# A change to a kernel

A Trainium2 kernel in raw Bass. Each change is traced through the code before it is run; then its result is given, and at the end why.

## The inputs

From the reference program:

~~~python
kernel_name = 'mk_macaron_d2_jaxref_r8_782ae7'
~~~

The reference program's inputs, by name, type and shape:

~~~text
L0_attn_hidden_states: float32 [1, 1024, 256]
L0_attn_Wq: float32 [256, 256]
L0_attn_Wk: float32 [256, 256]
L0_attn_Wv: float32 [256, 256]
L0_attn_Wo: float32 [256, 256]
L0_attn_learnable_bias: float32 [32, 128]
L0_attn_softmax_offset: float32 [32]
L0_ffn_gate_cp: float32 [2033]
L0_ffn_up_cp: float32 [2033]
L0_ffn_down_cp: float32 [2033]
L1_attn_w_q: float32 [256, 2048]
L1_attn_w_kv: float32 [256, 1024]
L1_attn_w_dense: float32 [2048, 256]
L1_ffn_w_gate_up: float32 [2048, 256]
L1_ffn_w_proj: float32 [256, 1024]
~~~

## The kernel

This version passes the check below. Parts that the changes do not touch are left out, as marked.

~~~python
import struct
from contextlib import ExitStack
import numpy as np
import concourse.bass as bass
from concourse import mybir
F32 = mybir.dt.float32
F32R = mybir.dt.float32r
BF16 = mybir.dt.bfloat16
F16 = mybir.dt.float16
U8 = mybir.dt.uint8
U32 = mybir.dt.uint32
ALU = mybir.AluOpType
ACT = mybir.ActivationFunctionType
AX_X = mybir.AxisListType.X
P = 128
S = 1024
D = 256
TB = S // P
KT = D // P
HALF = 512
# ... lines 21 to 30 left out
GH = 4
NG = H0 // GH
QK_ROWS = 72
ROWS = 96
STRIP_ROWS = 32
SEQ = 3 * BAND
STRIP = SEQ - STRIP_ROWS
# ... lines 38 to 58 left out
def shape_constants():
# ... lines 60 to 76 left out
    hi = round12(basis)
    lo = round12(basis - hi)
# ... lines 79 to 82 left out
    half = D0 // 2
# ... lines 84 to 100 left out
def build(nc, a):
    ctx = ExitStack()
    with ctx:
        def sem(name):
            return ctx.enter_context(nc.semaphore(name))
# ... lines 106 to 115 left out
        with ExitStack() as named:
            bank = [named.enter_context(nc.psum_tensor(f"bank{i}", [P, HALF], F32))[:, :] for i in range(8)]
        pair = [ctx.enter_context(nc.psum_tensor(f"pair{i}", [P, 2 * HALF], F32)) for i in range(4)]
        keep = Zone(16512)
        X = keep("X", [P, TB, D], F32)
# ... lines 121 to 126 left out
        identb = keep("identb", [P, P], BF16)
        flipb = keep("flipb", [ROWS, STRIP_ROWS], BF16)
# ... lines 129 to 159 left out
        sqa = z("sqa", [P, S], F32)
        OT = z("OT", [P, KT, S], F32)
# ... lines 162 to 164 left out
        QN = 1024
# ... lines 166 to 169 left out
        gcR = z("gcR", [ROWS, 3, NCHUNK], F32R)
        assert z.at <= zone_f
        z = Zone(zone_q)
        btab = z("btab", [ROWS, 2 * P], F32)
        btabR = z("btabR", [ROWS, 2 * P], F32R)
        mask_in = z("mask_in", [P, NCHUNK // 4], U32)
        mask_dn = z("mask_dn", [P, NCHUNK // 4], U32)
        assert z.at <= 229344
        flip = z("flip", [ROWS, STRIP_ROWS], F32)
        NSEQ, LSEQ = H0 + GH, SEQ - 1
        seq = z("seq", [NSEQ, SEQ], F32)
        seq_r = z("seq_r", [NSEQ, SEQ], F32)
        seqb = z("seqb", [NSEQ, 3, SEQ], BF16)
# ... lines 183 to 189 stand in the diff
        QT0 = z("QT0", [P, GH, S], BF16)
        zone_v = z.at
        V32 = z("V32", [P, 2, TB, GH, 32], F32)
        WOA = z("WOA", [P, 2, KT, D], F32R)
        MX = z("MX", [P, NG, TB, GH, 3], F32)
        assert z.at <= zone_f
        V9 = z("V9", [P, TB, H0, D0], F32)
        stripS = z("stripS", [P, GH, HALF], F32)
        stripT = z("stripT", [ROWS, 2, GH, STRIP], BF16)
        M3 = z("M3", [P, TB, GH, 3], BF16)
        mt = [z(f"mt{i}", [P, TB, GH], F32) for i in range(3)]
        EO = z("EO", [P, 2, TB, GH], F32)
        DEN = z("DEN", [P, TB, GH], F32)
        REC = z("REC", [P, TB, GH], F32)
        offb = z("offb", [P, H0], F32)
# ... lines 205 to 211 left out
        q_lo = z("q_lo", [P, QN], BF16)
# ... lines 213 to 217 left out
        q_dram = nc.dram_tensor("q_dram", (6, P, QN), BF16, kind="Internal").ap()
# ... lines 219 to 224 left out
        QT2 = z("QT2", [P, 2, GH, S], BF16)
        assert z.at <= ln_zone + 16384
        wa_raw = Zone(zone_z)("wa_raw", [P, KT, 4 * D], F32)
        z = Zone(zone_kt + 2 * GH * S)
        WQK = z("WQK", [P, 2, KT, 2, D], F32R)
        WV = z("WV", [P, 2, KT, D], F32R)
        assert z.at <= zone_kt + 6 * GH * S
        rope = Zone(zone_v)("rope", [P, 2, S], F32)
        qk_dram = nc.dram_tensor("qk_dram", (2, 3, D0, H0, S), BF16, kind="Internal").ap()
        def queries(g):
            return QT2[:, g % 3 - 1, :, :] if g % 3 else QT0[:, :, :]
# ... lines 236 to 263 left out
        m_in = [sem(f"m_in{i}") for i in range(2)]
# ... lines 265 to 271 left out
        QUANT_BANKS = [6, 7, 0, 1, 2, 3]
        QUANT_OPS = 8
# ... lines 274 to 276 left out
        PIECES = [(0, slice(0, NCHUNK // 2)), (1, slice(0, NCHUNK // 2)), (0, slice(NCHUNK // 2, NCHUNK)), (1, slice(NCHUNK // 2, NCHUNK)),
                  (2, slice(0, NCHUNK))]
# ... lines 279 to 288 left out
        def count_chunks(pieces):
            return max(CHUNKS.index(p) for p in pieces) + 1
        PASSES2 = ((0, 0), (0, 1))
        TILES1 = []
        for ib in range(TB):
            j0 = max(0, (ib + 1) * P - HALF)
            TILES1.append((ib, 0, j0, (ib + 1) * P - j0))
            for c, j in enumerate(range(0, j0, HALF)):
                TILES1.append((ib, c + 1, j, min(HALF, j0 - j)))
# ... lines 298 to 307 stand in the diff
            half, jb = UNITS2[u]
            i0 = max(HALF * half, P * jb)
            return i0, HALF * (half + 1) - i0
        def score_tiles(u):
            i0, ni = unit_columns(u)
# ... lines 313 to 327 stand in the diff
        def band_of(u):
            i0, ni = unit_columns(u)
            at = i0 - P * UNITS2[u][1]
            return min(2 * P - at, ni), at
# ... lines 332 to 343 stand in the diff
        RING += [("o", NG - 1, 1)]
# ... lines 345 to 352 stand in the diff
            if i < 0:
                eng.wait_ge(s["s1_max"], GH * N1)
            else:
                kind, n, h = RING[i]
                if kind == "s":
                    eng.wait_ge(s["s1_max"], n + 1)
                elif kind == "m":
                    eng.wait_ge(s["m_ev"], 2 * n + h + 1)
# ... lines 361 to 364 left out
        def unit_pair(u):
            return pair[(2, 3, 0, 1)[u]]
# ... lines 367 to 371 left out
        KV = [(kind, 2 * j + half if kind == "k" else 4 * half + j) for half in range(2) for kind in "kv" for j in range(4)]
        Q_FIRST = 14
        def kv_bank(t):
            return bank[(4 if t < 8 else 0) + t % 4]
        def kv_part(t, part):
            kind, i = KV[t]
            return KH1[:, part, i // 2, HALF * (i % 2):HALF * (i % 2 + 1)] if kind == "k" else VH1[:, part, i, :]
# ... lines 379 to 388 left out
        def q_at(n):
            if n == -1:
                return [(0, 0), (0, 1)]
            return [(n // TB + 1, Q_AT.index(n % TB))] if n % TB in Q_AT and n < STEPS - TB else []
# ... lines 393 to 414 left out
        def _(sp):
# ... lines 416 to 429 left out
            for rows, src in ((slice(0, H0), bc), (slice(H0, NSEQ), a["band_rows"][0:GH])):
                sp.dma_start(seq[rows, 0:2 * P], src[:, P - 1, :]).then_inc(s["seq_in"], 16)
                sp.dma_start(seq[rows, 2 * P:LSEQ], src[:, 0, P + 1:2 * P]).then_inc(s["seq_in"], 16)
# ... lines 433 to 438 left out
            off = a["off"]
            sp.dma_start(offb[:, :], bass.AP(off.tensor, off.offset, [[0, P], [1, H0]])).then_inc(s["off_in"], 16)
            def strip_first(v):
                if v >= 2 * GH:
                    sp.wait_ge(s["s1_max"], head_done(v // GH - 1, v % GH))
                sp.dma_start(stripS[:, v % GH, HALF - 2 * P:HALF], a["band_rows"][v]).then_inc(strip_s[v % GH], 16)
            def strips_second(g):
                if g == 0:
                    sp.wait_ge(s["seq_out"], 16)
                if g == 1:
                    sp.wait_ge(s["s1_max"], GH * N1)
# ... lines 450 to 452 left out
            def strips(row, buf, done):
                for q in range(3):
                    src = bass.AP(seq_dram.tensor, seq_dram.offset + SEQ * (NSEQ * q + row), [[1, STRIP_ROWS], [SEQ, GH], [1, STRIP]])
                    sp.dma_start(stripT[STRIP_ROWS * q:STRIP_ROWS * (q + 1), buf, :, :], src).then_inc(done, 16)
# ... lines 457 to 460 left out
            def load_heads(g, cols, done):
                heads = slice(GH * g, GH * (g + 1))
                to_q = queries(g)
                for r in range(3):
                    src = qk_dram[1, :, :, heads, cols].rearrange("a j h t -> (a j) h t")
                    sp.dma_start(KT3[24 * r:24 * (r + 1), g % 3, :, cols], src).then_inc(done, 16)
                    n = D0 * (3 - r)
                    src = qk_dram[0, r:3, :, heads, cols].rearrange("a j h t -> (a j) h t")
                    sp.dma_start(to_q[24 * r:24 * r + n, :, cols], src).then_inc(done, 16)
                    if r:
                        src = qk_dram[0, 0:r, :, heads, cols].rearrange("a j h t -> (a j) h t")
                        sp.dma_start(to_q[24 * r + n:24 * (r + 1), :, cols], src).then_inc(done, 16)
            def load_group(g):
# ... lines 474 to 479 left out
                load_heads(g, slice(0, S), qk_in[g % 3])
            def quant_load(c):
                if c < 4:
                    src = a["w_gu"][4 * P * c:4 * P * (c + 1), :].rearrange("(b p) d -> p b d", p=P)
                    sp.dma_start(q_raw[:, :].rearrange("p (b d) -> p b d", b=4), src).then_inc(s["quant_in"], 16)
                else:
                    sp.dma_start(q_raw[:, :], a["w_pj"][P * (c - 4):P * (c - 3), :]).then_inc(s["quant_in"], 16)
            def quant_turns(g):
                if g < 6:
                    if g:
                        sp.wait_ge(s["q_signs"], g)
                    quant_load(g)
                if g == 7:
                    sp.wait_ge(s["q_out"], 16 * 6)
# ... lines 494 to 501 stand in the diff
                strip_first(GH + h)
            sp.wait_ge(s["pads"], 2)
            for half in range(2):
                for q, done in enumerate(("p_hi", "p_mid")):
                    for u in (2 * half, 2 * half + 1):
                        sp.wait_ge(s[done], u + 1)
                        write_part(u, q)
                for u, done, n in (((0, "p_lo_d", 1), (1, "p_lo_d", 2)), ((2, "p_lo", 1), (3, "p_lo_d", 3)))[half]:
                    sp.wait_ge(s[done], n)
# ... lines 511 to 534 stand in the diff
                    sp.wait_ge(s["w1_lo"], c - 1)
                src = [a["w_dense"][0:8 * P, :].rearrange("(e p) n -> p e n", p=P), a["w_dense"][8 * P:16 * P, :].rearrange("(e p) n -> p e n", p=P),
                       a["w_kv"].rearrange("(k p) n -> p k n", p=P), a["w_q"][0:P, :], a["w_q"][P:2 * P, :]][c]
                dst = w_raw[:, c % 2, :]
                if c == 2:
                    dst = dst.rearrange("p (k n) -> p k n", k=2)
                elif c < 2:
                    dst = dst.rearrange("p (e n) -> p e n", e=8)
                sp.dma_start(dst, src).then_inc(raw_in[c % 2], 16)
            ov = a["out"][0].rearrange("(t p) d -> p t d", p=P)
            for tb in range(TB):
                sp.wait_ge(s["x_new"], 5 * TB + tb + 1)
                sp.dma_start(ov[:, tb, :], X[:, tb, :]).then_inc(s["out"], 16)
            sp.wait_ge(s["out"], 16 * TB)
        @block.gpsimd
        def _(pool):
# ... lines 551 to 586 left out
            def quantise(c):
# ... lines 588 to 593 left out
                pool.tensor_scalar(q_s[:, :], q_sum[:, :], 1.0 / QG, QMIN, ALU.mult, ALU.max).then_inc(s["q_ops"], 1)
                pool.wait_ge(s["q_ops"], b + 1)
                pool.tensor_scalar(q_t[:, :], q_s[:, :], 257.0 / 512.0, None, ALU.mult).then_inc(s["q_ops"], 1)
                pool.wait_ge(s["q_ops"], b + 2)
                pool.tensor_tensor(groups(q_hi), groups(q_abs), wide(q_t[:, :]), ALU.subtract).then_inc(s["q_ops"], 1)
                pool.wait_ge(s["q_ops"], b + 3)
                if c:
                    pool.wait_ge(s["q_out"], 16 * c)
                pool.tensor_scalar(q_lo[:, :], q_hi[:, :], 0.0, None, ALU.is_gt).then_inc(s["q_ops"], 1)
                pool.wait_ge(s["q_ops"], b + 4)
                pool.tensor_tensor(groups(q_hi), groups(q_lo), wide(q_s[:, :]), ALU.mult).then_inc(s["q_ops"], 1)
                pool.wait_ge(s["q_ops"], b + 5)
                pool.tensor_tensor(q_lo[:, :], q_hi[:, :], q_abs[:, :], ALU.subtract).then_inc(s["q_ops"], 1)
                pool.wait_ge(s["q_ops"], b + 6)
                pool.wait_ge(s["m_ops"], M_OPS * (2 * c + 5))
                pool.tensor_tensor(q_hi[:, :], q_abs[:, :], q_lo[:, :], ALU.add).then_inc(s["q_ops"], 1)
                pool.wait_ge(s["q_ops"], b + 7)
                pool.wait_ge(s["q_signs"], c + 1)
                pool.tensor_tensor(q_lo[:, :], q_hi[:, :], q_sign[:, :], ALU.mult).then_inc(s["q_ops"], 1)
                pool.wait_ge(s["q_ops"], b + 8)
            def pad_rows(g):
                pool.memset(KT3[64:P, g, :, :].bitcast(F32), TWO_ONES).then_inc(s["pads"], 1)
                pool.memset(queries(g)[64:P, :, :].bitcast(F32), 0.0).then_inc(s["pads"], 1)
# ... lines 617 to 619 left out
            pool.memset(MX[:, :, :, :, :], LOWEST).then_inc(s["pool_cst"], 1)
# ... lines 621 to 662 left out
        def _(act):
            def copy(out, in_):
                return act.activation(out, in_, ACT.Copy)
            def chunk_high(j):
                m, c = CHUNKS[j]
                act.wait_ge(s["sp_pred"], j + 1)
                copy(W0[:, m, 0, HALF * c:HALF * (c + 1)], bank[chunk_banks(j)[0]]).then_inc(s["sp_hi"], 1)
            def coefficients(i):
# ... lines 671 to 675 left out
                copy(gcR[0:SEG_ROWS, m, cols], cprow[:, m, cols]).then_inc(s["sp_gh"], 1)
            def coefficients_third(i):
                m, cols = PIECES[i]
                copy(gcR[2 * SEG_ROWS:ROWS, m, cols], cprow[:, m, cols]).then_inc(s["sp_g2"], 1)
            def transposed(i, halves=(0, 1)):
                for b in range(2 * halves[0], 2 * halves[-1] + 2):
                    act.wait_ge(s["ln_tr"], 4 * i + b + 1)
                    copy(lnH[:, b % 2, HALF * (b // 2):HALF * (b // 2 + 1)], bank[b]).then_inc(s["ln_hi"], 1)
            def finish(f, tc):
                act.wait_ge(s["down"], 2 * MT * f + MT * (tc + 1))
                for hh in range(2):
                    copy(OT[:, hh, HALF * tc:HALF * (tc + 1)], bank[2 * tc + hh]).then_inc(s["ot"], 1)
            def ffn(f, side=None):
                base, g = 2 * MT * f, f - 2
                n = NORM_AFTER[f]
                for t in range(2 * MT + 1):
                    if t < 2 * MT:
# ... lines 693 to 695 left out
                        act.activation(sil[:, t % 2, :], bank[4 + t % 2], ACT.Silu).then_inc(s["silu"], 1)
                    if f == 0 and t == 0:
                        coefficients_third(4)
                    if t >= 1:
# ... lines 700 to 703 left out
                        copy(hH[:, (base + u) % NHR, :], hf[:, u % 2, :]).then_inc(s["hhi"], 1)
# ... lines 705 to 716 left out
            def attention_weights(i):
                if i == 0:
                    act.wait_ge(s["wa_in"], 16)
                src = wa_raw[:, :, D * i:D * (i + 1)]
                if i < 2:
                    src = src.rearrange("p k (h j) -> p k j h", h=H0)
                    dst = WQK[:, 0, :, i, :].rearrange("p k (j h) -> p k j h", h=H0)
                    act.activation(dst, src, ACT.Copy, scale=(D0 ** -0.5, 1.0)[i]).then_inc(s["wa_hi"], 1)
                else:
                    copy((WV, WOA)[i - 2][:, 0, :, :], src).then_inc(s["wa_hi"], 1)
            def qkv():
                act.wait_ge(s["seq_out"], 16)
                for half in range(2):
                    if half == 0:
                        transposed(TR_OF_SUB[1], (1,))
                    for u in (2 * half, 2 * half + 1):
                        act.wait_ge(s["rt2"], 2 * u + 2)
                        copy(parts[:, u, 0, :, :], rt[:, u, :, :]).then_inc(s["p_hi"], 1)
                    for u in (2 * half, 2 * half + 1):
                        act.wait_ge(s["p_r1"], u + 1)
                        copy(parts[:, u, 1, :, :], rt[:, u, :, :]).then_inc(s["p_mid"], 1)
                    values_out(half)
            def values_out(half):
                for i in range(2 * half, 2 * half + 2):
                    act.wait_ge(s["v_mm"], i + 1)
                    copy(V9[:, 2 * i:2 * i + 2, :, :].rearrange("p t h d -> p (t h d)"), bank[4 + i]).then_inc(s["v9"], 1)
# ... lines 743 to 758 stand in the diff
                        i0, ni = unit_columns(u)
                        if n >= 4:
                            act.wait_ge(s["pv"], n - 3)
                        for k, hs in enumerate(score_tiles(u)):
                            i2 = at_s2(g, u, k)
                            act.wait_ge(s["s2"], i2 + 1)
                            src = score_bank(i2)[:, 0:len(hs) * ni].rearrange("p (h n) -> p h n", h=len(hs))
                            act.activation(PT[:, n % 4, hs[0]:hs[-1] + 1, 0:ni], src, ACT.Exp).then_inc(s["s2_exp"], 1)
                            if k == 1 and UNITS2[u][1] == 0 and n:
                                output_copy(n)
# ... lines 769 to 774 stand in the diff
                            signs(g)
                output_copy(NU * NG)
            def output_copy(n):
                g, half = (n - 1) // NU, UNITS2[(n - 1) % NU][0]
                act.wait_ge(s["pv"], n)
                if g:
                    act.wait_ge(s["otr"], 2 * (g - 1) + half + 1)
                copy(oS[:, HALF * half:HALF * (half + 1)], bank[ACC]).then_inc(s["acc_ev"], 1)
            def magnitudes(c):
                act.wait_ge(s["quant_in"], 16 * (c + 1))
                if c:
                    act.wait_ge(s["q_ops"], QUANT_OPS * c)
# ... lines 787 to 789 left out
            def quant_out(c):
                act.wait_ge(s["q_tr"], c + 1)
                src = bank[QUANT_BANKS[c]].bitcast(BF16)
                if c < 4:
                    copy(WGU1[:, :, 4 * P * c:4 * P * (c + 1)], src.rearrange("p (k n) -> p k n", k=2)).then_inc(s["q_ev"], 1)
                else:
                    copy(WD1[:, :, P * (c - 4):P * (c - 3)], src.rearrange("p (k n) -> p k n", k=8)).then_inc(s["q_ev"], 1)
            def layer1_weights(c):
                act.wait_ge(raw_in[c % 2], 16 * (c // 2 + 1))
                copy(layer1_part(c, 0), w_raw[:, c % 2, :]).then_inc(s["w1_hi"], 1)
            def queries_high(h, c):
                act.wait_ge(s["qp"], 2 * h + c + 1)
                copy(QH1[:, h % 2, 0, HALF * c:HALF * (c + 1)], rt_bank(("q", h, c))).then_inc(s["qp_hi"], 1)
            def grouped():
                for t in range(16):
# ... lines 805 to 812 left out
                    copy(kv_part(t, 0), kv_bank(t)).then_inc(s["k_hi"], 1)
                    if t in QUERY_WEIGHTS_AT:
                        layer1_weights(QUERY_WEIGHTS_AT[t])
                def scores(n):
                    ib = block_of(n)
# ... lines 818 to 824 left out
                for n in range(-1, LAST):
                    if 0 <= n - CT_LAG < STEPS and (n - CT_LAG) % 4 == 3:
# ... lines 827 to 831 left out
                        copy(CT1[h % 2][:, 0, HALF * (q % 2):HALF * (q % 2 + 1)], bank[6 + q % 2]).then_inc(s["ct_hi"], 1)
                    if 0 <= n - EV_LAG < STEPS:
                        m = n - EV_LAG
                        for c in tiles_t(m):
# ... lines 836 to 840 left out
                            copy(PT1[:, m % 3, 0, HALF * c:HALF * c + P * nb], rt_bank(use)[:, 0:P * nb]).then_inc(s["tp_hi"], 1)
# ... lines 842 to 882 left out
        def _(pe):
# ... lines 884 to 890 left out
            def chunk(j):
# ... lines 892 to 897 left out
                to, last = chunk_banks(j), chunk_before(j)
# ... lines 899 to 926 left out
            def back(f, tc):
# ... lines 928 to 930 left out
                for b in range(2):
                    for q in range(2):
                        for hh in range(2):
                            tb = 2 * b + q
# ... lines 935 to 937 left out
            def ffn(f, side=None):
# ... lines 939 to 941 left out
                def gate_up(t):
# ... lines 943 to 947 left out
                    for m, (b, name, freed) in enumerate(((4, "gate", "silu"), (6, "up", "h"))):
# ... lines 949 to 956 left out
                        products(bank[b + t % 2], lhs, lambda p, k: ln(p, k, HALF * tc, HALF), passes).then_inc(s[name], 1)
# ... lines 958 to 984 left out
            def qkv():
# ... lines 986 to 992 left out
                def project_v(half):
                    pe.wait_ge(s["rt1"], 3 * (half + 1))
                    for tb in range(4 * half, 4 * half + 4):
                        ins = products(bank[4 + tb // 2][:, D * (tb % 2):D * (tb % 2 + 1)], lambda p, k: ln(p, k, P * tb, P),
                                       lambda p, k: WV[:, p, k, :], PASSES3)
                        if tb % 2:
# ... lines 999 to 1011 left out
            def look1(i):
                g, h, k = LOOK1[i]
                ib, _, j0, nj = TILES1[k]
                use = ("s", i, 0)
                if h == 0 and k == 0:
                    pe.wait_ge(qk_in[g % 3], 16 * 8 * (g // 3 + 1))
                wait_ring(pe, use)
                pe.matmul(ring_bank(use)[:, 0:nj], queries(g)[0:ROWS, h, P * ib:P * (ib + 1)], KT3[0:ROWS, g % 3, h, j0:j0 + nj],
                          start=True, stop=True).then_inc(s["s1"], 1)
            def look1_pair(n):
                h0, k = PAIRS[n]
                ib, slot, j0, nj = TILES1[k]
                if n == 0:
                    pe.wait_ge(qk_first, 16 * 8)
                    pe.wait_ge(s["rt1"], 9)
                elif n == 1:
# ... lines 1028 to 1039 stand in the diff
                        pe.wait_ge(strip_f, 48)
                    w = min(2 * P, nj)
# ... lines 1042 to 1061 stand in the diff
                                    queries(g)[:, h, i0:i0 + ni], start=(j == 0), stop=True, skip_group_check=True)
                if band_of(u)[0] <= 0:
                    ins.then_inc(s["s2"], 1)
            def look2_bands(g, u):
                if u == 0:
                    pe.wait_ge(strip_t[g % 2], 48 * (g // 2 + 1))
                i0, ni = unit_columns(u)
                n, at = band_of(u)
                if n > 0:
                    for k, hs in enumerate(score_tiles(u)):
                        for j, h in enumerate(hs):
                            for q in range(4):
                                rows = slice(STRIP_ROWS * q, STRIP_ROWS * (q + 1))
                                first = STRIP_ROWS * (3 - q) + at
                                ins = pe.matmul(score_bank(at_s2(g, u, k))[rows, ni * j:ni * j + n], flipb[:, :],
                                                stripT[:, g % 2, h, first:first + n], start=False, stop=True, skip_group_check=True)
                        ins.then_inc(s["s2"], 1)
            def values(n):
                if n < 0:
                    return
                g, u = n // NU, n % NU
                half, jb = UNITS2[u]
                i0, ni = unit_columns(u)
                pe.wait_ge(s["s2_exp"], N2 * g + first2[u + 1])
                if u == 0:
                    pe.wait_ge(s["vst"], g + 1)
                if jb == 0:
# ... lines 1089 to 1095 stand in the diff
                ins.then_inc(s["pv"], 1)
            def outputs(g, w):
                use = ("o", g, w)
                pe.wait_ge(s["acc_ev"], 2 * g + w + 1)
                wait_ring(pe, use)
                for b in range(4):
                    ins = pe.transpose(ring_bank(use)[:, P * b:P * (b + 1)], oS[:, HALF * w + P * b:HALF * w + P * (b + 1)], ident)
                ins.then_inc(s["otr"], 1)
# ... lines 1104 to 1131 stand in the diff
                            look2(g, u, k)
                            for i in ahead[k - 1:k] if k else []:
                                look1(i)
                        look2_bands(g, u)
                        values(NU * g + u - 1)
                        for i in ahead[tiles - 1:]:
                            look1(i)
                        transposition(turn(g, u))
                values(NU * NG - 1)
                outputs(NG - 1, 1)
            def attention_out():
                pe.wait_ge(s["on"], 2 * NG)
# ... lines 1144 to 1147 left out
                for tb in range(TB):
                    if tb == 4:
                        pe.wait_ge(s["q_ev"], 2)
                    ins = products(bank[4 + tb // 2][:, D * (tb % 2):D * (tb % 2 + 1)], lambda p, k: ln(p, k, P * tb, P),
                                   lambda p, k: WOA[:, p, k, :], PASSES3)
                    if tb % 2:
                        ins.then_inc(s["wo_mm"], 1)
            def quant_turn(first, last):
                if first == 0:
                    pe.wait_ge(s["q_in"], 16)
                    pe.wait_ge(s["acc_ev"], 2 * NG)
                for c in range(first, last):
                    dst = bank[QUANT_BANKS[c]].bitcast(BF16)
                    for b in range(8):
                        src = q_keep[:, c, D * (b % 4) + P * (b // 4):D * (b % 4) + P * (b // 4 + 1)] if c < 4 else q_keep[:, c, P * b:P * (b + 1)]
                        ins = pe.transpose(dst[:, P * b:P * (b + 1)], src, identb[:, :])
# ... lines 1164 to 1174 left out
            def grouped():
                pe.wait_ge(s["w1_lo"], 3)
                for t in range(16):
                    kind, i = KV[t]
# ... lines 1179 to 1196 left out
                    to = kv_bank(t)
# ... lines 1198 to 1203 left out
                def scores(n):
                    h, ib = n // TB, block_of(n)
                    to = pair[n % 2]
# ... lines 1207 to 1210 left out
                    for c in range(1 if ib < 4 else 2):
                        nj = min(HALF, P * (ib + 1) - HALF * c)
# ... lines 1213 to 1225 left out
                for n in range(-1, LAST):
# ... lines 1227 to 1242 left out
                    if 0 <= n - PV_LAG < STEPS:
# ... lines 1244 to 1249 left out
                        to = bank[6 + (m // 4) % 2][:, P * (m % 4):P * (m % 4 + 1)]
# ... lines 1251 to 1256 left out
                for b in range(4):
                    for q in range(2):
                        for hh in range(2):
                            tb = 2 * b + q
# ... lines 1261 to 1284 left out
        def _(dve):
# ... lines 1286 to 1325 left out
                dve.tensor_tensor(W0[:, m, 1, cols], bank[chunk_banks(j)[0]], W0[:, m, 0, cols].bitcast(F32), ALU.subtract).then_inc(s["sp_lo"], 1)
# ... lines 1327 to 1366 left out
            def ffn(f, side=None):
                base, g = 2 * MT * f, f - 2
                n = NORM_AFTER[f]
                for t in range(2 * MT + 1):
                    if t < 2 * MT:
# ... lines 1372 to 1378 left out
                        dve.tensor_tensor(hf[:, t % 2, :], sil[:, t % 2, :], bank[6 + t % 2], ALU.mult).then_inc(s["h"], 1)
                    for j in chunks_in(f, t):
                        chunk_select(j)
                    if t >= 1:
                        u = base + t - 1
                        dve.wait_ge(s["hhi"], u + 1)
                        dve.tensor_tensor(hL[:, u % NHR, :], hf[:, u % 2, :], hH[:, u % NHR, :].bitcast(F32), ALU.subtract).then_inc(s["hlo"], 1)
# ... lines 1386 to 1399 left out
            def attention_weights(i):
                dve.wait_ge(s["wa_hi"], i + 1)
                src = wa_raw[:, :, D * i:D * (i + 1)]
                if i < 2:
                    src = src.rearrange("p k (h j) -> p k j h", h=H0)
                    hi, lo = (WQK[:, p, :, i, :].rearrange("p k (j h) -> p k j h", h=H0) for p in range(2))
                else:
                    hi, lo = ((WV, WOA)[i - 2][:, p, :, :] for p in range(2))
                for k in range(KT):
                    dve.scalar_tensor_tensor(out=lo[:, k], in0=src[:, k], scalar=D0 ** -0.5 if i == 0 else 1.0, in1=hi[:, k].bitcast(F32),
                                             op0=ALU.mult, op1=ALU.subtract).then_inc(s["wa_lo"], 1)
            def qkv():
                dve.wait_ge(s["rope_in"], 16)
                def rotate(u):
# ... lines 1414 to 1417 left out
                    dve.tensor_tensor(rt[:, u, :, :], ab, rope[:, 0, cols].unsqueeze(1).broadcast_to([P, 2, HALF]), ALU.mult).then_inc(s["rt1"], 1)
# ... lines 1419 to 1423 left out
                    for b in range(2):
                        dve.tensor_tensor(rt[:, u, b, :], rt[:, u, b, :], rs[:, b, :], (ALU.subtract, ALU.add)[b]).then_inc(s["rt2"], 1)
                def rest(u):
                    dve.wait_ge(s["p_hi"], u + 1)
                    dve.tensor_tensor(rt[:, u, :, :], rt[:, u, :, :], parts[:, u, 0, :, :], ALU.subtract).then_inc(s["p_r1"], 1)
                def low(u):
                    dve.wait_ge(s["p_mid"], u + 1)
                    dve.tensor_tensor(parts[:, u, 2, :, :], rt[:, u, :, :], parts[:, u, 1, :, :], ALU.subtract).then_inc(s["p_lo_d"], 1)
# ... lines 1432 to 1437 left out
                rest(0)
                rest(1)
# ... lines 1440 to 1443 left out
                rest(2)
                rest(3)
                low(3)
                dve.wait_ge(s["pool_cst"], 12)
            def maximum(i):
                g, h, k = LOOK1[i]
                ib, slot, j0, nj = TILES1[k]
                out = ring_bank(("s", i, 0))[:, 0:nj]
                mx = MX[:, g, ib, h, slot:slot + 1]
                if k == 0:
                    dve.wait_ge(strip_s[h], 16 * g)
                dve.wait_ge(s["s1"], i + 1)
                if slot == 0:
# ... lines 1457 to 1498 stand in the diff
                dve.wait_ge(s["den"], 2 * i + 1)
                dve.reciprocal(REC[:, tok, :], DEN[:, tok, :]).then_inc(s["den"], 1)
                dve.wait_ge(s["den"], 2 * i + 2)
                dst = xn[:, tok, GH * D0 * g:GH * D0 * (g + 1)].rearrange("p b (h e) -> p b h e", h=GH)
                dve.tensor_tensor(dst, o[:, :, :, 0:D0], REC[:, tok, :].unsqueeze(3).broadcast_to([P, 4, GH, D0]), ALU.mult).then_inc(s["on"], 1)
            def attention():
                for n in range(len(PAIRS)):
                    maximum_pair(n)
                for i in range(GH * N1, GH * N1 + LEAD_FIRST):
                    maximum(i)
                for g in range(NG):
                    for u in range(NU):
# ... lines 1511 to 1517 left out
                outputs(NG - 1, 1)
            def attention_out():
                transposed(2)
                for tb in range(TB):
                    dve.wait_ge(s["wo_mm"], tb // 2 + 1)
                    dve.tensor_tensor(X[:, tb, :], bank[4 + tb // 2][:, D * (tb % 2):D * (tb % 2 + 1)], X[:, tb, :], ALU.add).then_inc(s["x_new"], 1)
            def group_sums(c):
                dve.wait_ge(s["q_abs_"], c + 1)
                if c:
                    dve.wait_ge(s["q_ops"], QUANT_OPS * c)
                dve.tensor_reduce(q_sum[:, :], q_abs[:, :].rearrange("p (g e) -> p g e", e=QG), AX_X, ALU.add).then_inc(s["q_sums"], 1)
            def layer1_weights(c):
                dve.wait_ge(s["w1_hi"], c + 1)
                dve.tensor_tensor(layer1_part(c, 1), w_raw[:, c % 2, :], layer1_part(c, 0).bitcast(F32), ALU.subtract).then_inc(s["w1_lo"], 1)
            def queries_low(h, c):
                dve.wait_ge(s["qp_hi"], 2 * h + c + 1)
                cols = slice(HALF * c, HALF * (c + 1))
                dve.tensor_tensor(QH1[:, h % 2, 1, cols], rt_bank(("q", h, c)), QH1[:, h % 2, 0, cols], ALU.subtract).then_inc(s["qp_lo"], 1)
            def grouped():
                for t in range(16):
# ... lines 1538 to 1550 left out
                    dve.tensor_tensor(kv_part(t, 1), kv_bank(t), kv_part(t, 0), ALU.subtract).then_inc(s["k_lo"], 1)
                    if t in QUERY_WEIGHTS_AT:
                        layer1_weights(QUERY_WEIGHTS_AT[t])
                def scores(n):
                    ib = block_of(n)
# ... lines 1556 to 1558 left out
                    dve.tensor_reduce(mx1[:, n % 2:n % 2 + 1], pair[n % 2][:, 0:P * (ib + 1)], AX_X, ALU.max).then_inc(s["sc_mx"], 1)
# ... lines 1560 to 1563 left out
                def accumulate(b, c):
# ... lines 1565 to 1567 left out
                    src = rt_bank(use)
                    if b == 0:
                        dve.tensor_copy(acc, src).then_inc(s["dn_acc"], 1)
                    else:
                        dve.wait_ge(s["dn_acc"], 4 * (b - 1) + c + 1)
                        dve.tensor_tensor(acc, src, acc, ALU.add).then_inc(s["dn_acc"], 1)
                for n in range(-1, LAST):
# ... lines 1575 to 1582 left out
                    if 0 <= n - EV_LAG < STEPS:
                        m = n - EV_LAG
                        for c in tiles_t(m):
# ... lines 1586 to 1589 left out
                            dve.tensor_tensor(PT1[:, m % 3, 1, cols], rt_bank(use)[:, 0:P * nb], PT1[:, m % 3, 0, cols], ALU.subtract).then_inc(s["tp_lo"], 1)
# ... lines 1591 to 1688 left out
~~~

## The check

Each version is built for the chip and then run in the instruction-level simulator with its race detector on. The run must end, and the outputs must be finite and agree with the reference within bounds. A version can fail by a data race, a semaphore race, a deadlock, NaN or inf, wrong values, a read of memory that it has not written, or a refusal by the build. The simulator fills memory that was never written with NaN and refuses most reads of bytes that still belong to an earlier tile.

## Change 1, to the kernel above

~~~diff
--- before.py
+++ after.py
@@ -183,7 +183,7 @@
         assert z.at <= 229344
         seq_dram = nc.dram_tensor("seq_dram", (3, NSEQ, SEQ), BF16, kind="Internal").ap()
         z = Zone(zone_z)
-        MT3 = z("MT3", [3 * GH // 2, 2, S], BF16)
+        MT3 = z("MT3", [3 * GH, 2, HALF], BF16)
         oS = z("oS", [P, S], F32)
         zone_kt = z.at
         KT3 = z("KT3", [P, 3, GH, S], BF16)
@@ -298,10 +298,12 @@
         N1 = len(TILES1)
         PAIRS = [(h, k) for lo, hi in ((0, 4), (4, N1)) for h in range(0, GH, 2) for k in range(lo, hi)]
         LOOK1 = [(0, h + i, k) for h, k in PAIRS for i in range(2)]
-        LOOK1 += [(g, h, k) for g in range(1, NG) for h in range(GH) for k in range(N1)]
+        LOOK1 += [(g, h, k) for g in range(1, NG) for lo, hi in ((0, 4), (4, N1)) for h in range(GH) for k in range(lo, hi)]
         at_look1 = {t: i for i, t in enumerate(LOOK1)}
         def head_done(g, h):
             return at_look1[(g, h, N1 - 1)] + 1
+        def half_done(g, half):
+            return at_look1[(g, GH - 1, (3, N1 - 1)[half])] + 1
         UNITS2 = [(half, jb) for half in range(2) for jb in range(4 * half + 4)]
         NU = len(UNITS2)
         def unit_columns(u):
@@ -313,15 +315,14 @@
             return [(0, 1), (2, 3)] if 2 * ni <= HALF else [(0,), (1,), (2,), (3,)]
         first2 = [sum(len(score_tiles(v)) for v in range(u)) for u in range(NU + 1)]
         N2 = first2[NU]
-        LEAD, LEAD_FIRST = 16, 12
-        PER_UNIT = [[5, 4, 3, 3, 5, 5, 5, 5, 5, 5, 4, 3]]
+        LEAD, LEAD_FIRST, EARLY_PAIRS = 0, 6, 14
+        PER_UNIT = [[0, 0, 0, 0, 6, 6, 6, 6, 5, 5, 4, 4]]
         PER_UNIT += [[5, 4, 3, 2, 5, 5, 5, 5, 5, 4, 3, 2]] * (NG - 1)
         assert sum(PER_UNIT[0]) == GH * N1 + LEAD - LEAD_FIRST and sum(PER_UNIT[1]) == GH * N1
-        FIRST_TURNS = {PAIRS.index((0, N1 - 1)) + 2: 0}
-        TURNS = {1: ("o", -1, 1), 3: ("m", 1, 0), 5: ("o", 0, 0), 8: ("m", 1, 1)}
+        TURNS = {0: ("m", 0, 1), 1: ("o", -1, 1), 5: ("o", 0, 0), 8: ("m", 1, 0)}
         def turn(g, u):
             kind, d, h = TURNS.get(u, (None, -NG, 0))
-            return (kind, g + d, h) if 0 <= g + d < NG else None
+            return (kind, g + d, h) if 0 <= g + d < NG and (kind, g + d) != ("m", 0) else None
         def look1_at(g, u):
             first = (GH * N1 * (g + 1) + LEAD if g else GH * N1 + LEAD_FIRST) + sum(PER_UNIT[g][:u])
             return [i for i in range(first, first + PER_UNIT[g][u]) if i < len(LOOK1)]
@@ -332,12 +333,16 @@
         def at_s2(g, u, k):
             return N2 * g + first2[u] + k
         SCORE_BANKS = (2, 3, 4, 6)
+        FIRST_TILES = first2[4]
         def score_bank(i2):
-            return bank[SCORE_BANKS[i2 % 4]]
+            return bank[SCORE_BANKS[2 + i2 % 2 if i2 < FIRST_TILES else i2 % 4]]
+        def pair_of(n):
+            return pair[n % 3 if n < 8 else n % 2]
         ACC = 7
         RING = []
         for i in range(GH * N1, GH * N1 + LEAD_FIRST):
             RING += [("s", i, 0)]
+        RING.insert(2, ("m", 0, 1))
         for g in range(NG):
             for u in range(NU):
                 RING += [("s", i, 0) for i in look1_at(g, u)] + ([turn(g, u)] if turn(g, u) else [])
@@ -345,8 +350,8 @@
         at_ring = {u: i for i, u in enumerate(RING)}
         RING_BANKS = (0, 1, 5)
         def ring_bank(use):
-            if use[0:2] == ("m", 0):
-                return bank[6 + use[2]]
+            if use == ("m", 0, 0):
+                return bank[6]
             return bank[RING_BANKS[at_ring[use] % 3]]
         def wait_ring(eng, use):
             i = at_ring[use] - 3
@@ -494,8 +499,8 @@
                     sp.dma_start(q_keep[:, :, :], q_dram.rearrange("c p n -> p c n")).then_inc(s["q_in"], 16)
             def maxima_rows(g, half):
                 sp.wait_ge(s["m_ev"], 2 * g + half + 1)
-                for i in range(2):
-                    sp.dma_start(queries(g)[ROWS:ROWS + 3, 2 * half + i, :], MT3[3 * i:3 * i + 3, half, :]).then_inc(m_in[half], 16)
+                for h in range(GH):
+                    sp.dma_start(queries(g)[ROWS:ROWS + 3, h, HALF * half:HALF * (half + 1)], MT3[3 * h:3 * h + 3, half, :]).then_inc(m_in[half], 16)
             strips_second(0)
             strips(H0, 1, strip_f)
             for h in range(GH):
@@ -511,24 +516,24 @@
                     write_part(u, 2)
                 sp.wait_ge(qk_out[half], 16 * 6)
                 load_heads(0, slice(HALF * half, HALF * (half + 1)), (qk_first, qk_in[0])[half])
+            maxima_rows(0, 0)
             load_group(1)
-            maxima_rows(0, 0)
-            maxima_rows(0, 1)
             for g in range(NG):
+                maxima_rows(g, 1)
                 if g + 2 < NG:
                     load_group(g + 2)
                 if g + 1 < NG:
                     strips_second(g + 1)
                 quant_turns(g)
                 for half in range(2):
+                    if half and 1 <= g < 7:
+                        sp.wait_ge(s["q_ops"], QUANT_OPS * g)
+                        sp.dma_start(q_dram[g - 1], q_lo[:, :]).then_inc(s["q_out"], 16)
+                    if half and g + 1 < NG:
+                        maxima_rows(g + 1, 0)
                     for h in range(2 * half, 2 * half + 2):
                         if g + 2 < NG:
                             strip_first(GH * (g + 2) + h)
-                    if half and 1 <= g < 7:
-                        sp.wait_ge(s["q_ops"], QUANT_OPS * g)
-                        sp.dma_start(q_dram[g - 1], q_lo[:, :]).then_inc(s["q_out"], 16)
-                    if g + 1 < NG:
-                        maxima_rows(g + 1, half)
             sp.wait_ge(s["x_new"], 2 * TB)
             for c in range(5):
                 if c >= 2:
@@ -743,16 +748,15 @@
             def maxima(g, half):
                 act.wait_ge(s["m_tr"], 2 * g + half + 1)
                 if g:
-                    act.wait_ge(m_in[half], 32 * g)
-                copy(MT3[:, half, :], ring_bank(("m", g, half)).bitcast(BF16)[0:3 * GH // 2, :]).then_inc(s["m_ev"], 1)
+                    act.wait_ge(m_in[half], 16 * GH * g)
+                copy(MT3[:, half, :], ring_bank(("m", g, half)).bitcast(BF16)[0:3 * GH, 0:HALF]).then_inc(s["m_ev"], 1)
                 act.wait_ge(s["m_ops"], M_OPS * (2 * g + half + 1))
                 if g >= 2:
                     act.wait_ge(s["den"], 4 * (g - 2) + 3)
-                heads = slice(2 * half, 2 * half + 2)
-                act.activation(EO[:, g % 2, :, heads], mt[2][:, :, heads], ACT.Exp).then_inc(s["eo"], 1)
+                tok = slice(4 * half, 4 * half + 4)
+                act.activation(EO[:, g % 2, tok, :], mt[2][:, tok, :], ACT.Exp).then_inc(s["eo"], 1)
             def attention():
-                for half in range(2):
-                    maxima(0, half)
+                maxima(0, 0)
                 for g in range(NG):
                     for u in range(NU):
                         n = NU * g + u
@@ -769,6 +773,8 @@
                         use = turn(g, u)
                         if use and use[0] == "m":
                             maxima(use[1], use[2])
+                        if g == 0 and u == 3:
+                            maxima(0, 1)
                         if u == ABS_UNIT and g < 6:
                             magnitudes(g)
                         if u == SIGN_UNIT and g < 6:
@@ -1028,12 +1034,14 @@
                     pe.wait_ge(s["rt1"], 12)
                 elif n == 2:
                     pe.wait_ge(s["v9"], TB // 4)
-                elif n >= 3:
+                elif 3 <= n < 8:
                     pe.wait_ge(s["s1_max"], 2 * (n - 2))
+                elif n >= 8:
+                    pe.wait_ge(s["s1_max"], 2 * (n - 1))
                 if n == 2 * 4:
                     pe.wait_ge(qk_in[0], 16 * 8)
                 for i in range(2):
-                    ins = pe.matmul(pair[n % 3][:, HALF * i:HALF * i + nj], queries(0)[0:ROWS, h0 + i, P * ib:P * (ib + 1)], KT3[0:ROWS, 0, h0 + i, j0:j0 + nj],
+                    ins = pe.matmul(pair_of(n)[:, HALF * i:HALF * i + nj], queries(0)[0:ROWS, h0 + i, P * ib:P * (ib + 1)], KT3[0:ROWS, 0, h0 + i, j0:j0 + nj],
                                     start=True, stop=True, skip_group_check=True)
                 if slot == 0:
                     if n == 0:
@@ -1042,20 +1050,23 @@
                     for i in range(2):
                         for q in range(4):
                             first = STRIP_ROWS * (3 - q) + 2 * P - w
-                            ins = pe.matmul(pair[n % 3][STRIP_ROWS * q:STRIP_ROWS * (q + 1), HALF * i + nj - w:HALF * i + nj], flipb[:, :],
+                            ins = pe.matmul(pair_of(n)[STRIP_ROWS * q:STRIP_ROWS * (q + 1), HALF * i + nj - w:HALF * i + nj], flipb[:, :],
                                             stripT[:, 1, h0 + i, first:first + w], start=False, stop=True, skip_group_check=True)
                 ins.then_inc(s["s1"], 2)
             def look2(g, u, k):
                 i0, ni = unit_columns(u)
                 i2 = at_s2(g, u, k)
-                if u == 0 and k == 0:
-                    for half in range(2):
-                        pe.wait_ge(m_in[half], 32 * (g + 1))
-                if i2 >= 4:
+                if UNITS2[u][1] == 0 and k == 0:
+                    pe.wait_ge(m_in[UNITS2[u][0]], 16 * GH * (g + 1))
+                if i2 < 2:
+                    pe.wait_ge(s["s1_max"], 16)
+                    pe.wait_ge(s["m_ev"], 1)
+                elif i2 < FIRST_TILES:
+                    pe.wait_ge(s["s2_exp"], i2 - 1)
+                elif i2 < FIRST_TILES + 2:
+                    pe.wait_ge(s["s1_max"], GH * N1)
+                else:
                     pe.wait_ge(s["s2_exp"], i2 - 3)
-                else:
-                    pe.wait_ge(s["s1_max"], GH * N1)
-                    pe.wait_ge(s["m_ev"], 1)
                 jb = UNITS2[u][1]
                 for j, h in enumerate(score_tiles(u)[k]):
                     ins = pe.matmul(score_bank(i2)[:, ni * j:ni * (j + 1)], KT3[:, g % 3, h, P * jb:P * (jb + 1)],
@@ -1089,7 +1100,7 @@
                     if n:
                         pe.wait_ge(s["acc_ev"], 2 * g + half)
                     else:
-                        pe.wait_ge(s["m_ev"], 2)
+                        pe.wait_ge(s["v9"], TB // 2)
                 for h in range(GH):
                     ins = pe.matmul(bank[ACC][32 * h:32 * (h + 1), i0 - HALF * half:i0 - HALF * half + ni], V32[:, g % 2, jb, h, :],
                                     PT[:, n % 4, h, 0:ni], start=(jb == 0), stop=True, skip_group_check=True)
@@ -1104,28 +1115,41 @@
             def maxima(g, half):
                 use = ("m", g, half)
                 pe.wait_ge(s["m_ops"], M_OPS * (2 * g + half) + M_OPS - 1)
-                if g:
+                if (g, half) == (0, 0):
+                    pe.wait_ge(s["v9"], TB // 2)
+                else:
                     wait_ring(pe, use)
-                else:
-                    pe.wait_ge(s["v9"], TB // 2)
                 to = ring_bank(use).bitcast(BF16)
-                for tb in range(TB):
-                    src = M3[:, tb, 2 * half:2 * half + 2, :].rearrange("p h q -> p (h q)")
-                    ins = pe.transpose(to[0:3 * GH // 2, P * tb:P * (tb + 1)], src, identb[:, :])
+                for b in range(4):
+                    src = M3[:, 4 * half + b, :, :].rearrange("p h q -> p (h q)")
+                    ins = pe.transpose(to[0:3 * GH, P * b:P * (b + 1)], src, identb[:, :])
                 ins.then_inc(s["m_tr"], 1)
             def transposition(use):
                 if use:
                     (outputs if use[0] == "o" else maxima)(use[1], use[2])
+            def first_units():
+                n = EARLY_PAIRS
+                for u in range(4):
+                    for k in range(len(score_tiles(u))):
+                        look2(0, u, k)
+                        if n < len(PAIRS):
+                            look1_pair(n)
+                            n += 1
+                    look2_bands(0, u)
+                    values(u - 1)
+                for i in range(LEAD_FIRST):
+                    if i == 2:
+                        maxima(0, 1)
+                    look1(GH * N1 + i)
             def attention():
-                for n in range(len(PAIRS)):
+                for n in range(8):
                     look1_pair(n)
-                    if n in FIRST_TURNS:
-                        maxima(0, FIRST_TURNS[n])
-                for i in range(GH * N1, GH * N1 + LEAD_FIRST):
-                    look1(i)
-                maxima(0, 1)
+                maxima(0, 0)
+                for n in range(8, EARLY_PAIRS):
+                    look1_pair(n)
+                first_units()
                 for g in range(NG):
-                    for u in range(NU):
+                    for u in range(0 if g else 4, NU):
                         ahead = look1_at(g, u)
                         tiles = len(score_tiles(u))
                         for k in range(tiles):
@@ -1457,42 +1481,42 @@
                     dve.tensor_tensor_reduce(out, out, stripS[:, h, HALF - nj:HALF], 1.0, LOWEST, ALU.add, ALU.max, mx).then_inc(s["s1_max"], 1)
                 else:
                     dve.tensor_reduce(mx, out, AX_X, ALU.max).then_inc(s["s1_max"], 1)
-                if k == N1 - 1 and h % 2:
-                    maxima(g, h // 2)
+                if h == GH - 1 and k in (3, N1 - 1):
+                    maxima(g, int(k != 3))
             def maximum_pair(n):
                 h0, k = PAIRS[n]
                 ib, slot, j0, nj = TILES1[k]
                 dve.wait_ge(s["s1"], 2 * n + 2)
-                src = pair[n % 3][:, :].rearrange("p (h j) -> p h j", h=2)[:, :, 0:nj]
+                src = pair_of(n)[:, :].rearrange("p (h j) -> p h j", h=2)[:, :, 0:nj]
                 dve.tensor_reduce(MX[:, 0, ib, h0:h0 + 2, slot], src, AX_X, ALU.max).then_inc(s["s1_max"], 2)
-                if k == N1 - 1:
-                    maxima(0, h0 // 2)
+                if h0 == GH - 2 and k in (3, N1 - 1):
+                    maxima(0, int(k != 3))
             def maxima(g, half):
                 n = 2 * g + half
                 b = M_OPS * n
-                heads = slice(2 * half, 2 * half + 2)
-                top, rest, eo = (t[:, :, heads] for t in mt)
-                dve.wait_ge(s["s1_max"], head_done(g, 2 * half + 1))
+                tok = slice(4 * half, 4 * half + 4)
+                top, rest, eo = (t[:, tok, :] for t in mt)
+                dve.wait_ge(s["s1_max"], half_done(g, half))
                 if n:
                     dve.wait_ge(s["m_ops"], b)
-                dve.tensor_reduce(top, MX[:, g, :, heads, :], AX_X, ALU.max, negate=True).then_inc(s["m_ops"], 1)
+                dve.tensor_reduce(top, MX[:, g, tok, :, :], AX_X, ALU.max, negate=True).then_inc(s["m_ops"], 1)
                 dve.wait_ge(s["m_ops"], b + 1)
                 if g:
                     dve.wait_ge(s["m_tr"], n - 1)
                     dve.wait_ge(s["eo"], n - 1)
-                dve.tensor_copy(M3[:, :, heads, 0], top).then_inc(s["m_ops"], 1)
+                dve.tensor_copy(M3[:, tok, :, 0], top).then_inc(s["m_ops"], 1)
                 dve.wait_ge(s["m_ops"], b + 2)
-                dve.tensor_tensor(rest, top, M3[:, :, heads, 0], ALU.subtract).then_inc(s["m_ops"], 1)
+                dve.tensor_tensor(rest, top, M3[:, tok, :, 0], ALU.subtract).then_inc(s["m_ops"], 1)
                 dve.wait_ge(s["m_ops"], b + 3)
-                dve.tensor_copy(M3[:, :, heads, 1], rest).then_inc(s["m_ops"], 1)
+                dve.tensor_copy(M3[:, tok, :, 1], rest).then_inc(s["m_ops"], 1)
                 dve.wait_ge(s["m_ops"], b + 4)
-                dve.tensor_tensor(M3[:, :, heads, 2], rest, M3[:, :, heads, 1], ALU.subtract).then_inc(s["m_ops"], 1)
-                off = offb[:, GH * g + 2 * half:GH * g + 2 * half + 2].unsqueeze(1).broadcast_to([P, TB, 2])
+                dve.tensor_tensor(M3[:, tok, :, 2], rest, M3[:, tok, :, 1], ALU.subtract).then_inc(s["m_ops"], 1)
+                off = offb[:, GH * g:GH * (g + 1)].unsqueeze(1).broadcast_to([P, 4, GH])
                 dve.tensor_tensor(eo, top, off, ALU.add).then_inc(s["m_ops"], 1)
             def outputs(g, w):
                 i = 2 * g + w
                 dve.wait_ge(s["otr"], i + 1)
-                dve.wait_ge(s["eo"], 2 * g + 2)
+                dve.wait_ge(s["eo"], 2 * g + w + 1)
                 tok = slice(4 * w, 4 * (w + 1))
                 o = ring_bank(("o", g, w)).rearrange("p (b h e) -> p b h e", b=4, h=GH)
                 dve.tensor_tensor(DEN[:, tok, :], o[:, :, :, D0], EO[:, g % 2, tok, :], ALU.add).then_inc(s["den"], 1)
~~~

### Trace

1. Hunks in order.
 - `MT3` becomes [12, 2, 512] BF16, 2048 bytes per partition instead of 4096, so `oS`, `zone_kt` and all after them move.
 - `LOOK1` orders groups from 1 on by half; `half_done` is new.
 - `LEAD, LEAD_FIRST, EARLY_PAIRS = 0, 6, 14`; `PER_UNIT[0]` and `TURNS` change; `FIRST_TURNS` goes.
 - `score_bank` uses two banks below `FIRST_TILES`; `pair_of` is new; `RING` gains ("m", 0, 1); `ring_bank` keeps bank 6 for ("m", 0, 0) only.
 - sp: `maxima_rows` sends four DMAs per half; calls move.
 - act: `maxima` works by token half; (0, 1) moves behind unit 3.
 - pe: waits in `look1_pair`, `look2` and `values` change; `maxima`, new `first_units`, `attention`.
 - dve: `maximum`, `maximum_pair`, `maxima` and `outputs` work by token half.

2. Constants. `TILES1` has one tile for each of ib 0 to 3 and two for each of ib 4 to 7, so N1 = 12 and k = 3 closes tokens 0 to 511. `PAIRS` has 24 entries: 0 to 7 with k < 4, 8 to 23 with k ≥ 4. `UNITS2` has 12 units. The first four have ni = 512, 384, 256, 128, so `score_tiles` gives 4, 4, 2, 2 tiles and `FIRST_TILES` = 12. The sum of `PER_UNIT[0]` is 24 + 18 = 42 = 48 + 0 - 6, so the assertion holds.

3. `MT3` space. `wa_raw` takes 2·1024·4 = 8192 bytes from `zone_z`. Before, `MT3` plus `oS` filled exactly that; now they end at 6144 (if Zone adds no padding), so `KT3` slot 0 begins inside the tail of `wa_raw`. Does `pad_rows(0)` write there before `attention_weights(2)` or `(3)` has read it? The Pool calls and their waits are left out, so this remains a possible race that the printed lines neither close nor prove.

4. Pair banks. n = 8 goes to pair 0, last used by n = 6, and waits `s1_max` ≥ 14, which covers pairs 0 to 6. n = 9 goes to pair 1, last used by n = 7, and waits 16. n = 23 waits 44, covering n = 21. Each count fits its bank.

5. Transposes. M3[:, 4*half + b, :, :] is [128, 12]; rows come out as 3h + q, and MT3[3h:3h+3, half, :] goes to queries rows 96 to 98 in that half's columns. `look1` reads rows 0 to 95 only, so it does not meet these writes. `m_in` grows by 64 per group and half, matching `16 * GH * (g + 1)`. The act rewrite of `MT3` waits for 64·g. These agree.

6. Ring. The start is s48, s49, m(0,1), s50 and so on, on banks 0, 1, 5. The first three wait `s1_max` ≥ 48. s52 reuses bank 5 and waits `m_ev` ≥ 2, which ACT gives behind unit 3; PE issues that transpose at i == 2, before s52. No cycle arises here, provided units 0 to 3 get through.

7. Score banks, first unit. For i2 = 0..11 the banks alternate 4, 6. i2 = 0 and 1 wait `s1_max` ≥ 16 (pair 2 is free of bank 4) and `m_ev` ≥ 1 (bank 6 evacuated). i2 = 2 reuses bank 4 and waits `pe.wait_ge(s["s2_exp"], i2 - 1)`, so `s2_exp` ≥ 1. Who can give that increment? ACT, after `act.wait_ge(s["s2"], i2 + 1)`, needs `s2` ≥ 1 for tile 0.

8. Who raises `s2`? In `look2` only `if band_of(u)[0] <= 0: ins.then_inc(s["s2"], 1)`. For unit 0: jb = 0, i0 = 0, at = 0, and min(256, 512) = 256, which is positive. So `look2` raises nothing, and the increment belongs to `look2_bands`, whose loop ends each tile with `ins.then_inc(s["s2"], 1)`.

9. PE order in `first_units`, u = 0: `look2(0, 0, 0)`, pair 14, `look2(0, 0, 1)`, pair 15, `look2(0, 0, 2)`, and so on; only after k = 3 comes `look2_bands(0, u)`. At k = 2, PE waits for `s2_exp` ≥ 1. ACT, past `maxima(0, 0)`, sits at `s2` ≥ 1. That increment is in a PE instruction placed after the waiting one. Matmuls start and complete in program order, as the Trainium skill states on its TensorE page, and the wait stands in PE's one stream, so the band matmul cannot come forward.

10. Can any other increment break it? In the printed code `s2_exp` comes only from ACT's Exp in its unit loop, and that needs `s2`. Group 0 comes first, so neither semaphore has an earlier count to draw on. The old code used four banks and waited `i2 - 3`: tile k of a four-tile unit then depended only on an earlier unit, whose bands were already issued. With two banks, k = 2 and 3 depend on tiles 0 and 1 of the same unit. The cycle is certain: PE on `s2_exp`, ACT on `s2`.

11. Does PE reach that point? `maxima(0, 0)` needs `m_ops` ≥ 5 (DVE after pair 7) and `v9` ≥ 4. Pairs 8 to 15 need only `s1_max` values that DVE gives from finished pairs, and `qk_in[0]`, loaded by sp before `maxima_rows(0, 0)`. `m_in[0]` ≥ 64 follows from `m_ev` = 1 through sp, which issues `maxima_rows(0, 0)` before `load_group(1)`. So PE arrives at i2 = 2 and stops.

12. Remaining places. i2 = 12, 13 on banks 2, 3 wait `s1_max` ≥ 48; i2 = 14 on bank 4 waits `s2_exp` ≥ 11, covering i2 = 10; i2 = 15 on bank 6 waits 12, covering i2 = 11. `values(0)` takes bank 7 after `v9` ≥ 4. `outputs` with `eo` ≥ 2g + w + 1 matches the token half of `EO`. The DVE waits `m_tr` and `eo` ≥ n - 1 protect the same half of the previous group. These counts are sound.

13. Weighing. The stop at the third score tile of unit 0 holds on every schedule and rests on printed lines. The overlap of `wa_raw` with `KT3` depends on unseen Pool waits and ranks below it. The forecast is a deadlock: PE waits for an exponential whose score tile it has yet to complete with its bands.

Verdict before the run: it deadlocks (chance of passing: 3 in 100).

### Result

The version failed with a data race.

~~~text
RaceCondition: Single-core race (core 0)
WRITE(KT3_92) without proper synchronization with prior op WRITE(wa_raw_122) that updates wa_in to 16, but this WRITE only waited on wa_in >= 0. The prior op is SDMA packets on HWDGE queue of SP (qSPDynamicHW) engines 0,1,2,3,4,5,6,7,8,9,10,11,12,13,14,15 (#16 on engine 0).
Prior Instruction I-158 :  SP DMACopy wait:S[sp_lo]>=12 out=[dt.float32@wa_raw_122_set:[[2048, 128], [1024, 2], [1, 1024]]] in=[dt.float32@wqkvo_set:[[1024, 128], [131072, 2], [1, 1024]]] queue=qSPDynamicHW mode=Copy oob_is_err=True cce_op=AluOpType.bypass single_packet=False ant_dge_precooked=True  update:S[wa_in]+=16
Current Instruction I-507 :  PL Memset wait:S[sp_lo]>=12 out=[dt.float32@KT3_92_set+393216:[[6144, 64], [1, 2048]]] mode=Const constant=1065369472  update:S[pads]++1
~~~

## Trying a fix

Step 3 found it: I-507's memset of KT3_92 follows I-158's load of wa_raw_122 with wa_in >= 0, 16 being needed. `oS` must end at `zone_z` + 8192 again. Steps 7 to 10 hold too: each early score tile needs its bands before the next reuse of its bank.

~~~diff
--- before.py
+++ after.py
@@ -185,4 +185,5 @@
         z = Zone(zone_z)
         MT3 = z("MT3", [3 * GH, 2, HALF], BF16)
+        z = Zone(zone_z + 4 * (KT * 4 * D - S))
         oS = z("oS", [P, S], F32)
         zone_kt = z.at
@@ -1074,6 +1075,6 @@
                 if band_of(u)[0] <= 0:
                     ins.then_inc(s["s2"], 1)
-            def look2_bands(g, u):
-                if u == 0:
+            def look2_bands(g, u, only=None):
+                if u == 0 and not only:
                     pe.wait_ge(strip_t[g % 2], 48 * (g // 2 + 1))
                 i0, ni = unit_columns(u)
@@ -1081,4 +1082,6 @@
                 if n > 0:
                     for k, hs in enumerate(score_tiles(u)):
+                        if only is not None and k != only:
+                            continue
                         for j, h in enumerate(hs):
                             for q in range(4):
@@ -1133,8 +1136,8 @@
                     for k in range(len(score_tiles(u))):
                         look2(0, u, k)
+                        look2_bands(0, u, k)
                         if n < len(PAIRS):
                             look1_pair(n)
                             n += 1
-                    look2_bands(0, u)
                     values(u - 1)
                 for i in range(LEAD_FIRST):
~~~

`oS` and `KT3` return to their old offsets, so the memset is clear of `wa_raw`, and no space total grows. All of units 0 to 3 have bands, so `s2` still rises once per tile, now before tile i2 + 2 waits. The risk is in left-out lines: an `ABS_UNIT` below 3 would leave ACT waiting for `quant_in`, and earlier writes of `PT` may meet an older tenant. Passing is somewhat likelier than not. Chance of passing: 60 in 100.

The patched version passed the check.

The run confirms that the edits together pass; the patched version was not run on a chip. `oS` placed 4096 bytes past `zone_z` removes the overlap without any wait. The try says that `oS` must end at `zone_z` + 8192, which is too strict: the overlap could also stay if waits put the memset after the load of `wa_raw` and after the last reads of the shared bytes, provided that no cycle follows. Bands per tile remove the circular wait. Neither hunk was tested alone. The patch gives up the 2048 bytes that the smaller `MT3` freed, now a gap before `oS`. The forecast guessed at `ABS_UNIT` and the older tenants of `PT`, both left out.

## Why change 1 failed

The rule is the race detector's: two agents' accesses to the same bytes, at least one of them a write, need an order between them, such as semaphore waits give, directly or through a chain. Before the change disjoint addresses made that unnecessary, since `MT3` plus `oS` spanned exactly `wa_raw`. A chip could be harmed too: the Trainium skill says engines synchronise only through semaphores. A late memset spoils the last two weight blocks at k = 1 on partitions 64 to 127; a late load spoils the pads.

For the deadlock, a wait in PE's stream may need only increments that PE's earlier instructions make possible; four banks kept that true. The failing run reported only the race, and the deadlock alone was not run.

The trace in hindsight. Step 3 found the place and the right bytes, but step 13 ranked it below the deadlock. It asked only whether the pads precede the reads by `attention_weights(2)` or `(3)`; the reported pair is the load of `wa_raw` against the memset.

Two printed facts deserved weight. No hunk touches Pool, so its waits were written for a layout in which slot 0 lay just past `wa_raw` and needed no order with it. And `sp.wait_ge(s["pads"], 2)` stands before the first `write_part`, hence before the heads reach `KT3` and before any score tile. If `pad_rows(0)` gives those two counts, which the left-out Pool calls would show, such a race is met earlier than the stop in step 9. The exact Pool wait is not in the printed code, so before the run this made the race likely rather than certain. The message prints it: the memset waits for `sp_lo` ≥ 12, the same wait as the load's, and so the two may be in flight together.

Steps 7 to 10 recount correctly, and that fault is real by the code, but it comes later in the program. The patched version mends both, so its pass does not show what the deadlock alone would have reported.

To carry over. When a buffer shrinks in a hand-laid zone, recompute where every later buffer starts against other tensors placed over the same zone; where a new overlap appears and no wait, old or new, is seen to order its accesses, treat a race as likely and ask which fault the program meets first.
